# A change to a kernel

A Trainium2 kernel in raw Bass. Each change is traced through the code before it is run; then its result is given, and at the end why.

## The inputs

The reference program's inputs, by name, type and shape:

~~~text
x: float32 [64, 32, 256]
ctx_1024: float32 [64, 257, 256]
mask_Bx1xSxS2_bf0: bool [64, 1, 32, 257]
L0_xattn_q_w: float32 [256, 256]
L0_xattn_q_b: float32 [256]
L0_xattn_k_w: float32 [256, 256]
L0_xattn_k_b: float32 [256]
L0_xattn_v_w: float32 [256, 256]
L0_xattn_v_b: float32 [256]
L0_xattn_o_w: float32 [256, 256]
L0_xattn_o_b: float32 [256]
L0_attn_Wq: float32 [256, 256]
L0_attn_bq: float32 [256]
L0_attn_Wk: float32 [256, 256]
L0_attn_bk: float32 [256]
L0_attn_Wv: float32 [256, 256]
L0_attn_bv: float32 [256]
L0_attn_Wo: float32 [256, 256]
L0_attn_bo: float32 [256]
L0_ffn_weight: float8_e4m3fn [256, 256]
L0_ffn_weight_scale: float32 []
L0_ffn_bias: float32 [256]
L1_xattn_w_q: float32 [256, 256]
L1_xattn_b_q: float32 [256]
L1_xattn_w_k: float32 [256, 256]
L1_xattn_b_k: float32 [256]
L1_xattn_w_v: float32 [256, 256]
L1_xattn_b_v: float32 [256]
L1_xattn_w_o: float32 [256, 256]
L1_xattn_b_o: float32 [256]
L1_attn_gate_w1: float32 [256, 64]
L1_attn_gate_b1: float32 [64]
L1_attn_gate_w2: float32 [64, 32]
L1_attn_gate_b2: float32 [32]
L1_attn_U_w: float32 [256, 32]
L1_attn_V_w: float32 [256, 32]
L1_attn_conv_w: float32 [256, 3]
L1_attn_out_w: float32 [32, 256]
L1_attn_out_b: float32 [256]
L1_ffn_router_w: float32 [256, 8]
L1_ffn_router_b: float32 [8]
L1_ffn_sw1: float32 [256, 512]
L1_ffn_sb1: float32 [512]
L1_ffn_sw2: float32 [512, 256]
L1_ffn_sb2: float32 [256]
L1_ffn_rw1: float32 [8, 256, 512]
L1_ffn_rb1: float32 [8, 512]
L1_ffn_rw2: float32 [8, 512, 256]
L1_ffn_rb2: float32 [8, 256]
~~~

## The kernel

This version passes the check below. Parts that the changes do not touch are left out, as marked.

~~~python
from contextlib import ExitStack
import numpy as np
import concourse.bass as bass
from concourse import mybir
F32 = mybir.dt.float32
F32R = mybir.dt.float32r
BF16 = mybir.dt.bfloat16
I32 = mybir.dt.int32
U8 = mybir.dt.uint8
FP8 = mybir.dt.float8e4
ALU = mybir.AluOpType
ACT = mybir.ActivationFunctionType
AX = mybir.AxisListType
B, S, D = 64, 32, 256
SK = 257
SP = SK + SK % 2
P = 128
NT = B * S // P
BT = P // S
H, DH = 16, 16
G = H // BT
DO = DH + 1
L = BT
LAST = 32
KC = D // P
U = 4
R, GH = 32, 64
E, HID = 8, 512
HM = HID // P
TG = 4
TOP = 2
SLOTS = (TOP * B * S + E * (P - 1)) // P
# ... lines 33 to 36 left out
def build(nc, a):
    with ExitStack() as ctx:
        def sb(name, shape, dt=F32):
            return ctx.enter_context(nc.sbuf_tensor(name, shape, dt))
        def sem(name):
            return ctx.enter_context(nc.semaphore(name))
        x1_weights = ctx.enter_context(ExitStack())
        def x1_sb(name, shape, dt=F32):
            return x1_weights.enter_context(nc.sbuf_tensor(name, shape, dt, side="right"))
        class Scratch(ExitStack):
            def __call__(self, name, shape, dt=F32):
                return self.enter_context(nc.sbuf_tensor(name, shape, dt))
        psum = ctx.enter_context(nc.psum_tensor("psum", [P, 8, 512], F32))
# ... lines 50 to 53 left out
        ident = sb("ident", [P, P])
# ... lines 55 to 65 left out
        def hold(eng, semaphore, count):
            if eng not in passed:
                passed[eng] = sem(f"passed_{len(passed)}")
            eng.wait_ge(semaphore, count)
            eng.sem_inc(passed[eng], 1)
        def link(dve, ins, n=1):
            ins.then_inc(chain, 1)
# ... lines 73 to 84 left out
        def pool_rstd(pool, stats, count, g):
# ... lines 86 to 90 left out
            own = slice(g * U, (g + 1) * U)
# ... lines 92 to 124 left out
        def dve_rstd(dve, n):
# ... lines 126 to 132 left out
            ins = nc.vector.tensor_tensor(r, r, s, ALU.mult)
            ins.then_inc(rstd_ready, 1)
# ... lines 135 to 154 left out
        for name, cross in (("xattn0", True), ("attn0", False)):
            c = Small(name, cross)
            c.weights_loaded, c.bias_product = sem(f"{name}_weights_loaded"), sem(f"{name}_bias_product")
            c.bias_ready, c.qk_bias_loaded = sem(f"{name}_bias_ready"), sem(f"{name}_qk_bias_loaded")
            c.ctx_loaded = [sem(f"{name}_ctx_loaded{u}") for u in range(U if cross else 0)]
# ... lines 160 to 172 left out
        def small_tensor(pe):
            def bias_product(c):
                pe.wait_ge(c.weights_loaded, 16 * 4)
# ... lines 176 to 179 left out
            def step(n, live):
# ... lines 181 to 188 left out
                if live(3):
                    t, u = n(3)
                    pe.wait_ge(sm["pT_ready"], t + 1)
# ... lines 192 to 198 left out
                    mm.then_inc(sm["pv_done"], 1)
# ... lines 200 to 211 left out
                if live(0):
                    t, u = n(0)
                    c = layer(t)
                    kv = sm_cT if c.cross else sm_xT
                    pe.wait_ge(c.weights_loaded, 16 * 4)
# ... lines 217 to 219 left out
                    if c.cross:
                        pe.wait_ge(c.ctx_loaded[u], 16 // U * (t - u) + 16)
# ... lines 222 to 227 left out
                    nc.tensor.matmul(psum[:, QK + t % 2, :], bias_pick[:], c.b_parts[:], start=False, stop=True,
                                     skip_group_check=True).then_inc(sm["qk_done"], 1)
                if live(0):
                    t, u = n(0)
                    c = layer(t)
                    kv = sm_cT if c.cross else sm_xT
# ... lines 234 to 262 left out
        def small_scalar(act):
            nc.scalar.preload_act_table(ACT.Exp)
            act.wait_ge(sm_zeroed, 2)
            def step(n, live):
# ... lines 267 to 275 left out
                if live(0):
# ... lines 277 to 280 left out
                    nc.scalar.activation(sm_xT[:, u, :, :].rearrange("p k s -> p (k s)"), psum[:, XT, 0:D],
                                         ACT.Copy).then_inc(sm["xT_ready"], 1)
                if live(1):
                    t, u = n(1)
                    act.wait_ge(sm["v_done"], t + 1)
                    if t >= U:
                        act.wait_ge(sm["pv_done"], t - U + 1)
                    nc.scalar.activation(sm_v[:, u, :, 0:DH], psum[:, V, 0:D].rearrange("p (h d) -> p h d", d=DH),
                                         ACT.Copy).then_inc(sm["v_ready"], 1)
                if live(4):
                    t, u = n(4)
                    act.wait_ge(sm["oT_done"], t + 1)
                    if t >= U:
                        act.wait_ge(sm["out_done"], t - U + 1)
                    nc.scalar.activation(sm_oT[:, u, :, :].rearrange("p k s -> p (k s)"), psum[:, OUT, 0:D],
                                         ACT.Copy).then_inc(sm["oT_ready"], 1)
                if live(2):
# ... lines 298 to 303 stand in the diff
        def small_vector(dve):
            def bias(c):
                dve.wait_ge(c.bias_product, 1)
                dve.wait_ge(c.weights_loaded, 16 * 4)
                nc.vector.tensor_tensor(c.b_o[:], psum[:, OUT, 0:D], c.b_o[:], ALU.add).then_inc(c.bias_ready, 1)
            bias(smalls[0])
            dve.wait_ge(sm_zeroed, 2)
            heads = lambda v: v.rearrange("p (h d) -> p h d", d=DH)
            def step(n, live):
                if live(4):
                    t, u = n(4)
                    dve.wait_ge(sm["rinv_ready"], t + 1)
                    if t >= U:
                        dve.wait_ge(sm["oT_done"], t - U + 1)
                    nc.vector.tensor_tensor(heads(sm_o[:, u, :]), psum[:, O, 0:H * DO].rearrange("p (h d) -> p h d", d=DO)[:, :, 0:DH],
                                            sm_rinv[:, u, :].unsqueeze(2).broadcast_to([P, H, DH]), ALU.mult).then_inc(sm["o_ready"], 1)
# ... lines 320 to 336 left out
                if live(2):
                    t, u = n(2)
                    dve.wait_ge(sm["scores_done"], t + 1)
                    nc.vector.tensor_reduce(sm_max[:, u, :], psum[:, SC + t % 2, :].rearrange("p (h s) -> p h s", s=S), AX.X,
                                            ALU.max).then_inc(sm["max_ready"], 1)
                if live(3):
                    t, u = n(3)
                    dve.wait_ge(sm["pv_done"], t + 1)
                    nc.vector.reciprocal(sm_rinv[:, u, :], psum[:, O, DH:H * DO:DO]).then_inc(sm["rinv_ready"], 1)
# ... lines 346 to 354 left out
                if live(2):
                    t, u = n(2)
                    dve.wait_ge(sm["max_ready"], t + 1)
                    nc.vector.tensor_tensor(sm_p[:, u, :].rearrange("p (h s) -> p h s", s=S),
                                            psum[:, SC + t % 2, :].rearrange("p (h s) -> p h s", s=S),
                                            sm_max[:, u, :].unsqueeze(2).broadcast_to([P, H, S]), ALU.subtract).then_inc(sm["shifted"], 1)
# ... lines 361 to 381 left out
                if live(2):
                    t, u = n(2)
                    dve.wait_ge(sm["exp_ready"], t + 1)
                    if t >= U:
                        dve.wait_ge(sm["pv_done"], t - U + 1)
                    nc.vector.transpose(sm_pT[:, u, :], sm_p[:, u, :]).then_inc(sm["pT_ready"], 1)
# ... lines 388 to 400 left out
        def small_bias(pool, c):
            def split(ins):
                ins.then_inc(sm["bias_split"], 1)
# ... lines 404 to 406 left out
            low = slice(2 * S, P)
# ... lines 408 to 414 left out
        def small_pool(pool):
# ... lines 416 to 419 left out
            for t in range(len(smalls) * NT):
# ... lines 421 to 425 left out
                if t == 8:
                    small_bias(pool, smalls[1])
                if t >= 10 and t % U == 2 and (t - 10) // U < NT // U + 2:
                    g = (t - 10) // U
# ... lines 430 to 435 stand in the diff
        f8_bits = sb("f8_bits", [P, KC * D], U8)
        f8_w = sb("f8_w", [P, KC, D], BF16)
        f8 = {s: sem(f"ffn0_{s}") for s in (
            "weights_loaded", "w_ready", "norm_ready", "amax_ready", "scale_ready", "inv_ready", "scaled", "exponent_ready",
# ... lines 440 to 444 left out
        def ffn_weights(dve):
            dve.wait_ge(f8["weights_loaded"], 16 * 3)
# ... lines 447 to 474 left out
        def ffn_outputs(dve, i):
# ... lines 476 to 478 left out
                dve.wait_ge(f8["out_done"], U * i + 2 * (u // 2 + 1))
                dve.wait_ge(f8["x_biased"], t + 1)
                nc.vector.scalar_tensor_tensor(out=x[:, t, :], in0=fed(u), scalar=f8_total[:, i % 2, u:u + 1],
                                               in1=x[:, t, :], op0=ALU.mult, op1=ALU.add).then_inc(f8["x_updated"], 1)
# ... lines 483 to 489 stand in the diff
                if i > 0:
                    ffn_magic(dve, i)
                    ffn_outputs(dve, i - 1)
                if i + 1 < ROUNDS:
                    ffn_scales(dve, i + 1)
                for u in range(U):
                    dve.wait_ge(f8["added"], U * i + u + 1)
                    nc.vector.tensor_tensor(f8_q[:, u, :], f8_xn[:, i % 2, u, :], f8_magic[:, u, :], ALU.subtract).then_inc(f8["q_ready"], 1)
# ... lines 498 to 517 left out
        def ffn_tensor(pe, i):
# ... lines 519 to 528 left out
            for v in range(PAIRS):
# ... lines 530 to 532 left out
                for u in range(2 * v, 2 * v + 2):
                    for k in range(KC):
                        mm = nc.tensor.matmul(fed(u), f8_qT[:, u, k, :], f8_w[:, k, :], start=(k == 0), stop=(k == KC - 1),
                                              skip_group_check=True)
# ... lines 537 to 543 left out
        def ffn_scalar(act):
            def scale(i):
                act.wait_ge(f8["inv_ready"], i + 1)
                for u in range(U):
                    v = f8_xn[:, i % 2, u, :]
# ... lines 549 to 554 stand in the diff
                if i > 0:
                    queries_normalise(act, i - 1)
                for v in range(PAIRS):
                    act.wait_ge(f8["qT_done"], U * i + 2 * v + 2)
                    if i > 0:
                        act.wait_ge(f8["out_done"], U * (i - 1) + 2 * v + 2)
                    nc.scalar.activation(f8_qT[:, 2 * v:2 * v + 2, :, :].rearrange("p u k s -> p (u k s)"),
                                         psum[:, v, :].bitcast(BF16)[:, 0:2 * D], ACT.Copy).then_inc(f8["qT_ready"], 2)
# ... lines 563 to 574 left out
        x1_wq = x1_sb("x1_wq", [P, KC, D])
        x1_wk = x1_sb("x1_wk", [P, KC, D])
        x1_wv = x1_sb("x1_wv", [P, KC, D])
        x1_wo = x1_sb("x1_wo", [P, KC, D])
        x1_bq = x1_sb("x1_bq", [P, KC])
# ... lines 580 to 605 stand in the diff
                    pe.wait_ge(x1["xT_ready"], PAIRS * (i - 1) + v + 1)
                for n in range(2):
                    for k in range(KC):
                        mm = nc.tensor.transpose(psum[:, 4 + v, (n * KC + k) * P:(n * KC + k + 1) * P],
                                                 x1_xn[:, 2 * v + n, k * P:(k + 1) * P], ident[:])
                mm.then_inc(x1["xT_done"], 1)
            pe.wait_ge(x1["xT_ready"], PAIRS * (i + 1))
# ... lines 613 to 621 left out
        def queries_normalise(act, i):
            group_ready(act, "xattn1", i)
            if i > 0:
                act.wait_ge(x1["xT_done"], PAIRS * i)
# ... lines 626 to 629 left out
        def queries_scalar(act, i):
            if i > 0:
                act.wait_ge(x1["q_done"], KC * i)
            for v in range(PAIRS):
                act.wait_ge(x1["xT_done"], PAIRS * i + v + 1)
                nc.scalar.activation(x1_xT[:, :, v * 2 * P:(v + 1) * 2 * P].rearrange("p k (u s) -> p k u s", u=2),
                                     psum[:, 4 + v, :].rearrange("p (u k s) -> p k u s", u=2, k=KC), ACT.Copy).then_inc(x1["xT_ready"], 1)
# ... lines 637 to 640 left out
        def context_high(act, t, par, k):
            act.wait_ge(x1["ctx_loaded"], 16 * (t + 1))
            nc.scalar.activation(x1_cs[par][0][:, k, :], x1_ctx[:, k, :], ACT.Copy).then_inc(x1["ctx_high"], 1)
        def mask(act, t, par):
            act.wait_ge(x1["mask_loaded"], 16 * (t + 1))
# ... lines 646 to 654 stand in the diff
        def kv_bank(n):
            return psum[:, n % 2, :]
        def place(kind, b=0):
            return next(n for n, (k, bb, _) in enumerate(PIECES) if (k, bb) == (kind, b))
        def kv_count(n, t):
            return len(PIECES) // 2 * (t + 1) + n // 2 - (LEAD // 2 - 1)
        def kv_free(eng, n, t):
            eng.wait_ge(x1[f"kv{n % 2}_free"], kv_count(n, t))
        def kv_done(eng, n, t):
            eng.wait_ge(x1[f"kv{n % 2}_done"], kv_count(n, t))
        def kv_taken(eng, n, t):
            eng.wait_ge(x1[f"kv{n % 2}_free"], kv_count(n, t) + 1)
# ... lines 667 to 677 left out
        def exact(out, pairs, first, last, **kw):
            for n, (v, w) in enumerate(pairs):
                mm = nc.tensor.matmul(out, v, w, start=(first and n == 0), stop=(last and n == len(pairs) - 1), **kw)
            return mm
        def parts(v, w):
# ... lines 683 to 690 stand in the diff
            kind, b, whose = PIECES[n]
            kv_free(pe, n, t)
            if kind == "none" or not there:
                pe.sem_inc(x1[f"kv{n % 2}_done"], 1)
                pe.sem_inc(x1[f"kv{n % 2}_free"], 1)
                return
            ct = x1_cs[(par + 1) % 2 if whose == 1 else par]
# ... lines 698 to 708 stand in the diff
                               k == 0, k == KC - 1)
            elif kind == "v":
                for c0 in range(2):
                    cols = slice(b * SP + c0 * P, b * SP + (c0 + 1) * P)
                    for k in range(KC):
# ... lines 714 to 720 stand in the diff
                    mm = nc.tensor.matmul(out[:, 0:D], x1_oT[:, k * P:(k + 1) * P], x1_wo[:, k, :],
                                          start=(k == 0), stop=(k == KC - 1))
            mm.then_inc(x1[f"kv{n % 2}_done"], 1)
        def x1_tensor(pe):
            pe.wait_ge(f8["x_updated"], NT)
            def piece(n, t, par, there):
                x1_piece(pe, n, t, par, there)
            def scores(t, par, b):
                for m in range(KC):
                    kv_taken(pe, place(f"k{m}", b), t - (b == 0))
                if b == 0:
                    pe.wait_ge(x1["q_spread"], t + 1)
                if not (isinstance(t, int) and t + b == 0):
                    pe.wait_ge(x1["max_ready"], J * t + G * b)
                for m in range(KC):
                    for rg in range(G):
                        rows = slice(32 * rg, 32 * rg + 32)
# ... lines 738 to 740 left out
            def turn(t, b, c):
# ... lines 742 to 744 left out
                pe.wait_ge(x1["exp_ready"], J * t + G * b + CB * (c + 1))
                if not (isinstance(n, int) and n == 0):
                    pe.wait_ge(x1["pT_ready"], n)
# ... lines 748 to 751 left out
                mm.then_inc(x1["pT_done"], 1)
            def values(t, b, c):
                pe.wait_ge(x1["pT_ready"], 2 * BT * t + 2 * b + c + 1)
                if c == 0:
                    kv_taken(pe, place("v", b), t - (b == 0))
                    if b == 0 and not (isinstance(t, int) and t == 0):
                        pe.wait_ge(x1["heads_ready"], t)
                for r in range(CB):
                    rg = CB * c + r
                    n = column(b, rg)
                    for k in range(2):
                        for j in range(L):
                            mm = nc.tensor.matmul(psum[S * j:S * (j + 1), 7, n * DH:(n + 1) * DH], x1_pT[:, c, r, k, j * S:(j + 1) * S],
                                                  x1_v[:, b % 2, k, (j * G + rg) * DH:(j * G + rg + 1) * DH],
                                                  start=(b == 0 and rg == 0 and k == 0), stop=False, skip_group_check=True)
# ... lines 767 to 775 stand in the diff
                for b in range(BT):
                    if own:
                        scores(t, par, b)
                    if b == 0:
                        piece(0, t, par, before)
                        if before:
                            values(t - 1, BT - 1, 1)
                    elif own:
                        values(t, b - 1, 1)
                    here = own if b < BT - 1 else after
                    k = place("k0", (b + 1) % BT)
                    piece(k, t, par, here)
                    if b == 0 and before:
                        last_key(t)
                    piece(k + 1, t, par, here)
                    if own:
                        turn(t, b, 0)
# ... lines 793 to 807 stand in the diff
                nc.scalar.activation(x1_v[:, b % 2, :, :].rearrange("p c n -> p (c n)"), kv_bank(n),
                                     ACT.Copy).then_inc(x1[f"kv{n % 2}_free"], 1)
            take_values(place("v", 0), -1)
            def tile(t, par, before, own, after):
                for b in range(BT):
# ... lines 813 to 824 stand in the diff
                            nc.scalar.activation(x1_p[:, n, :], x1_s[:, rg, :], ACT.Exp, bias=x1_nmax[:, par, n:n + 1], scale=-1.0,
                                                 accum_out=x1_sum[:, par, n:n + 1]).then_inc(x1["exp_ready"], 1)
                    if after and b in (0, 1):
                        context_high(act, t + 1, 1 - par, b)
                    if after and b == 2:
                        mask(act, t + 1, 1 - par)
                    if own if b < BT - 1 else after:
                        take_values(place("v", (b + 1) % BT), t)
            x1_tiles(act, tile)
        def x1_vector(dve):
            def take_keys(b, t):
                for m in range(KC):
                    n = place(f"k{m}", b)
                    kv_done(dve, n, t)
                    nc.vector.tensor_scalar(x1_k[:, b % 2, m, :], kv_bank(n)[:, 0:SP], x1_bk[:, m:m + 1], None,
                                            ALU.add).then_inc(x1[f"kv{n % 2}_free"], 1)
            take_keys(0, -1)
            def tile(t, par, before, own, after):
                for b in range(BT):
                    if own:
                        if b == 0:
                            dve.wait_ge(x1["mask_ready"], 1 + t + 1)
                        hold(dve, x1["scores_done"], BT * t + b + 1)
                        for rg in range(G):
# ... lines 849 to 851 left out
                            nc.vector.tensor_tensor_reduce(out=x1_s[:, rg, :], in0=psum[:, 2 + rg, 0:SK], in1=x1_mask[par][:, b, :], scale=1.0,
                                                           scalar=-2 * MASKED, op0=ALU.add, op1=ALU.min,
                                                           accum_out=x1_nmax[:, par, n:n + 1]).then_inc(x1["max_ready"], 1)
                    if b == 0 and before:
                        dve.wait_ge(x1["exp_ready"], J * t)
                        nmax, rinv = x1_nmax[:, 1 - par, :], x1_rinv[:]
                        nc.vector.tensor_scalar(x1_void[:], nmax, 1e10, 0.0, ALU.mult, ALU.mult)
                        nc.vector.reciprocal(rinv, x1_sum[:, 1 - par, :]).then_inc(x1["rinv_ready"], 1)
                        dve.wait_ge(x1["rinv_ready"], 2 * t - 1)
                        nc.vector.tensor_tensor(rinv, rinv, x1_void[:], ALU.add).then_inc(x1["rinv_ready"], 1)
                    if own if b < BT - 1 else after:
                        take_keys((b + 1) % BT, t)
                    if b == 0 and before:
                        dve.wait_ge(x1["rinv_ready"], 2 * t)
                        dve.wait_ge(x1["last_done"], t)
                        nc.vector.tensor_tensor(x1_o[:].rearrange("p (n d) -> p n d", d=DH),
                                                psum[:, 7, 0:D].rearrange("p (n d) -> p n d", d=DH),
                                                x1_rinv[:].unsqueeze(2).broadcast_to([P, J, DH]), ALU.mult).then_inc(x1["heads_ready"], 1)
                    for c in range(2):
                        if b == 1 and c == 1 and before:
# ... lines 872 to 875 left out
                            nc.vector.tensor_tensor(row, kv_bank(n)[:, 0:D], row, ALU.add).then_inc(x1[f"kv{n % 2}_free"], 1)
# ... lines 877 to 879 left out
                        dve.wait_ge(x1["pT_done"], n + 1)
                        if not (isinstance(n, int) and n < 2):
                            dve.wait_ge(x1["pv_done"], n - 1)
                        nc.vector.tensor_copy(x1_pT[:, c].rearrange("p r k s -> p (r k s)"), psum[:, 6, :]).then_inc(x1["pT_ready"], 1)
                    if b == 0 and before:
                        dve.wait_ge(x1["heads_ready"], t)
                        nc.vector.transpose(x1_oT[:], x1_o[:]).then_inc(x1["oT_ready"], 1)
                    if b == BT - 1 and before:
                        n = place("out")
                        hold(dve, x1[f"kv{n % 2}_free"], kv_count(n, t) + 1)
                        nc.vector.bn_stats(bn_out[:, bass.ds(t - 1, 1), :].rearrange("p o c -> p (o c)"),
                                           x[:, bass.ds(t - 1, 1), :].rearrange("p o c -> p (o c)")).then_inc(x1["stats_ready"], 1)
# ... lines 892 to 898 stand in the diff
                nc.gpsimd.tensor_tensor(low[:], w[:], high[:].bitcast(F32), ALU.subtract).then_inc(x1["w_split"], 1)
        def x1_context(eng, t, par):
            high, low = x1_cs[par]
            eng.wait_ge(x1["ctx_high"], KC * (t + 1))
            eng.tensor_tensor(low[:], x1_ctx[:], high[:].bitcast(F32), ALU.subtract).then_inc(x1["ctx_split"], 1)
        def x1_queries(pool, t, par):
            if isinstance(t, int) and t == 0:
                pool.wait_ge(x1["q_ready"], KC)
            for half in range(2):
                for m in range(KC):
                    ins = nc.gpsimd.tensor_tensor(x1_qs[:, par, m, :, half * S:(half + 1) * S],
# ... lines 910 to 917 stand in the diff
            def tile(t, par, before, own, after):
                if after:
                    if before:
                        pool.wait_ge(x1["scores_done"], BT * t + 1)
                    x1_context(pool, t + 1, 1 - par)
                    x1_queries(pool, t + 1, 1 - par)
# ... lines 924 to 939 stand in the diff
        mx_b1 = sb("mx_b1", [GH, 1])
        mx_w2 = sb("mx_w2", [GH, R])
        mx_b2 = sb("mx_b2", [GH + R, 1])
        mx_conv = sb("mx_conv", [P, KC, 3])
# ... lines 944 to 946 left out
        mx = {s: sem(f"mix1_{s}") for s in (
            "weights_loaded", "taps_ready", "bias_ready", "norm_ready", "xT_done", "xT_ready", "huv_done", "h_ready",
# ... lines 949 to 951 left out
        def mix_vector(dve):
            dve.wait_ge(mx["weights_loaded"], 16 * 8)
# ... lines 954 to 987 left out
        def mix_tensor(pe):
            pe.wait_ge(mx["weights_loaded"], 16 * 8)
# ... lines 990 to 997 left out
            for i in range(ROUNDS):
# ... lines 999 to 1016 left out
                for u in range(U):
                    nc.tensor.matmul(bank(u, 0)[:, 0:D], mx_glob[on_u, u * P:(u + 1) * P], mx_wo[on_u, :], start=False, stop=True,
                                     skip_group_check=True).then_inc(mx["out_done"], 1)
        def mix_scalar(act):
# ... lines 1021 to 1023 left out
            def take(i):
                for u in range(U):
                    act.wait_ge(mx["xT_done"], U * i + (u // 2 + 1) * 2)
                    for j, (s0, s1) in enumerate(((0, S - 1), (0, S), (1, S))):
                        src = turned(u).rearrange("p (k b s) -> p k b s", k=KC, b=BT)
                        dst = mx_xT[i % 2][:, j, :, 1 + u * P:1 + (u + 1) * P].rearrange("p k (b s) -> p k b s", b=BT)
                        ins = nc.scalar.activation(dst[:, :, :, s0:s1], src[:, :, :, s0:s1], ACT.Copy)
                    ins.then_inc(mx["xT_ready"], 1)
# ... lines 1032 to 1057 left out
        me_rows = nc.dram_tensor("moe1_rows", (NT * P, D), F32).ap()
# ... lines 1059 to 1066 left out
        def moe_prep_vector(dve):
            dve.wait_ge(me["weights_loaded"], 16 * 14)
# ... lines 1069 to 1071 left out
        def moe_prep_tensor(pe):
            pe.wait_ge(me["weights_loaded"], 16 * 14)
# ... lines 1074 to 1093 left out
        def moe_prep_scalar(act):
            act_sqrt(act, "moe1")
            def turn(i):
                for v in range(PAIRS):
                    n = PAIRS * i + v
                    ready(act, "xT_done", n + 1)
                    nc.scalar.activation(me_xT[:, :, n * 2 * P:(n + 1) * 2 * P].rearrange("p k (u s) -> p k u s", u=2),
                                         turned_tokens(i, v).rearrange("p (u k s) -> p k u s", u=2, k=KC),
                                         ACT.Copy).then_inc(me["xT_ready"], 1)
# ... lines 1103 to 1105 left out
            nc.scalar.activation(me_pr[:], me_pr[:], ACT.Exp).then_inc(me["exp_ready"], 1)
        def moe_gates(dve):
# ... lines 1108 to 1111 left out
            nc.vector.tensor_tensor(me_pr[:], me_pr[:], me_st[:].unsqueeze(2).broadcast_to(wide), ALU.subtract).then_inc(me["logits_read"], 1)
            dve.wait_ge(me["exp_ready"], 1)
# ... lines 1114 to 1129 left out
        def moe_slots(dve):
            ready(dve, "counted", 1)
            wide = [P, E, NT]
            before, count = (counts(k).rearrange("p (e t) -> p e t", e=E) for k in range(2))
# ... lines 1134 to 1151 left out
            place = [P, TOP * NT, SLOTS]
            nc.vector.tensor_tensor(me_at, me_high[:].unsqueeze(2).broadcast_to(place),
                                    me_first[:].unsqueeze(1).broadcast_to(place), ALU.is_equal).then_inc(me["high_ready"], 1)
# ... lines 1155 to 1166 left out
        def tokens_here(c):
            here = [P, NT, P]
            n = slice(c * NT, (c + 1) * NT)
            nc.vector.tensor_tensor(me_here[:, n, :], me_low[:, n].unsqueeze(2).broadcast_to(here),
                              me_lane[:].unsqueeze(1).broadcast_to(here), ALU.is_equal).then_inc(me["here_ready"], 1)
# ... lines 1172 to 1245 left out
        def tokens_place(act):
            ready(act, "high_ready", 1)
            nc.scalar.activation(me_place[:, :, 0], me_at, ACT.Copy, scale=me_row1[:, 0:1]).then_inc(me["place_ready"], 1)
# ... lines 1249 to 1272 left out
        def slot_tensor(pe):
# ... lines 1274 to 1286 left out
            for i in range(SLOTS + 1):
# ... lines 1288 to 1307 left out
                own = e
                if i + 1 < SLOTS:
                    e = expert_of(pe, i + 1)
        def slot_scalar(act):
            def turn(i):
# ... lines 1313 to 1315 left out
                nc.scalar.activation(me_sT[:, i % 2].rearrange("p k s -> p (k s)"), psum[:, 4 + i % 2, 0:D], ACT.Copy).then_inc(me["sT_ready"], 1)
# ... lines 1317 to 1319 left out
            for i in range(SLOTS):
# ... lines 1321 to 1326 left out
                for m in range(HM):
                    ins = nc.scalar.activation(me_hT[:, i % 2, m, :], psum[:, i % 2, m * P:(m + 1) * P], ACT.Gelu,
                                               bias=me_eb1[:, bass.ds(e, 1), m:m + 1].rearrange("p e m -> p (e m)"))
                ins.then_inc(me["s_h_ready"], 1)
# ... lines 1331 to 1357 left out
        def moe_pool(pool):
            pool.wait_ge(me["weights_loaded"], 16 * 14)
# ... lines 1360 to 1377 left out
        def moe_sync(sp):
# ... lines 1379 to 1382 left out
            for dst, src in ((me_keep, "keep"), (me_one, "one"), (me_first, "first"), (me_count, "count"), (me_lane, "lane"),
                             (me_tile, "tile"), (me_spare, "spare"), (me_row1, "row1"), (me_again, "again")):
                sp.dma_start(dst[:], a[f"moe1_{src}"]).then_inc(me["weights_loaded"], 16)
# ... lines 1386 to 1389 left out
            rows = me_rows.rearrange("(t p) c -> p t c", p=P)
            for gr in range(NG):
                ready(sp, "norm_ready", TG * (gr + 1))
                sp.dma_start(rows[:, TG * gr:TG * (gr + 1), :], me_xn[:, TG * gr:TG * (gr + 1), :]).then_inc(me["rows_written"], 16)
# ... lines 1394 to 1407 left out
        with Scratch() as scratch:
# ... lines 1409 to 1432 left out
            sm_k = scratch("sm_k", [P, 2, H // 2, 4, DH])
# ... lines 1434 to 1442 left out
        with Scratch() as scratch:
            x1_p = scratch("x1_p", [P, J, SK])
            x1_k = scratch("x1_k", [P, 2, KC, SP])
            x1_s = scratch("x1_s", [P, G, SK])
# ... lines 1447 to 1463 stand in the diff
            mx_taps = scratch("mx_taps", [P, KC, 3, P])
            mx_xT = [scratch(f"mx_xT{n}", [P, 3, KC, U * P + 2]) for n in range(2)]
            mx_h = scratch("mx_h", [GH, U * P])
            mx_gate = scratch("mx_gate", [GH + R, U * P])
# ... lines 1468 to 1528 left out
        def _(sp):
# ... lines 1530 to 1535 left out
            for c in smalls:
                sp.dma_start(c.b_qk[:], a[f"{c.name}_b_qk"]).then_inc(c.qk_bias_loaded, 16)
                for w, dst in (("w_qkv", c.w_qkv), ("w_o", c.w_o), ("b_v", c.b_v), ("b_o", c.b_o)):
                    sp.dma_start(dst[:], a[f"{c.name}_{w}"]).then_inc(c.weights_loaded, 16)
                if c.cross:
                    for u in range(U):
                        sp.dma_start(sm_cT[:, u], a["ctx32"][u]).then_inc(c.ctx_loaded[u], 16)
            sp.dma_start(f8_bits[:], a["ffn0_w"]).then_inc(f8["weights_loaded"], 16)
            sp.dma_start(f8_ws[:], a["ffn0_ws"]).then_inc(f8["weights_loaded"], 16)
            sp.dma_start(f8_bias[:], a["ffn0_bias"]).then_inc(f8["weights_loaded"], 16)
            c = small["xattn0"]
            for t in range(U, NT):
# ... lines 1548 to 1554 stand in the diff
                sp.dma_start(dst, a[f"mix1_{src}"]).then_inc(mx["weights_loaded"], 16)
            for dst, src in ((me_ws, "ws"), (me_b1, "b1"), (me_b2, "b2"), (me_rw, "rw"), (me_rb, "rb")):
                sp.dma_start(dst[:], a[f"moe1_{src}"]).then_inc(me["weights_loaded"], 16)
            sp.dma_start(x1_ctx[:], a["ctx"][0]).then_inc(x1["ctx_loaded"], 16)
            sp.dma_start(x1_mask8[:], a["mask"][0]).then_inc(x1["mask_loaded"], 16)
            with sp.Fori(1, NT) as t:
                hold(sp, x1["ctx_split"], t)
                sp.dma_start(x1_ctx[:], a["ctx"][t]).then_inc(x1["ctx_loaded"], 16)
                hold(sp, x1["mask_ready"], 1 + t)
                sp.dma_start(x1_mask8[:], a["mask"][t]).then_inc(x1["mask_loaded"], 16)
            moe_sync(sp)
        @block.tensor
        def _(pe):
            pe.wait_ge(consts_loaded, 16 * 8)
# ... lines 1569 to 1574 stand in the diff
                    queries_tensor(pe, i - 1)
            x1_first_pieces(pe)
            queries_tensor(pe, ROUNDS - 1)
            x1_tensor(pe)
            mix_tensor(pe)
# ... lines 1580 to 1620 left out
        def _(pool):
            pool.sem_inc(x1["mask_ready"], 1)
# ... lines 1623 to 1628 left out
            nc.gpsimd.tensor_copy(ident_b[:], ident[:]).then_inc(consts_cast, 1)
            nc.gpsimd.tensor_copy(causal_b[:], causal[:]).then_inc(consts_cast, 1)
            nc.gpsimd.tensor_copy(bias_pick[:], bias_rows[:].broadcast_to([P, P])).then_inc(consts_cast, 1)
# ... lines 1632 to 1636 left out
def layout(inputs):
    f = {k: np.asarray(v) for k, v in inputs.items()}
    out = {}
    rows = lambda w: np.ascontiguousarray(w.reshape(KC, P, -1).transpose(1, 0, 2))
    wide = lambda v: np.ascontiguousarray(np.broadcast_to(v.reshape(1, -1), (P, v.size)))
    half = np.array([h * DH + d for h in range(H) for d in list(range(0, DH, 2)) + list(range(1, DH, 2))])
    out["x"] = f["x"].reshape(B * S, D)
    ctx = f["ctx_1024"].reshape(NT, BT, SK, KC, P).transpose(0, 4, 3, 1, 2)
# ... lines 1645 to 1651 stand in the diff
    out["mask"] = np.ascontiguousarray(np.broadcast_to(masks, (NT, L, S, BT, SK))).reshape(NT, P, BT * SK)
    for name, q, k, v, o, perm in (
            ("xattn0", "L0_xattn_q", "L0_xattn_k", "L0_xattn_v", "L0_xattn_o", slice(None)),
            ("attn0", "q", "k", "v", "o", half)):
        if name == "xattn0":
# ... lines 1657 to 1661 left out
        out[f"{name}_w_qkv"] = rows(np.concatenate([w[0][:, perm], w[1][:, perm], w[2]], axis=1))
        out[f"{name}_w_o"] = rows(w[3])
        out[f"{name}_b_qk"] = wide(np.concatenate([b[0][perm], b[1][perm]]))
# ... lines 1665 to 1698 left out
    out["moe1_one"] = np.ones((P, E), np.float32)
    out["moe1_first"] = wide(P * np.arange(SLOTS, dtype=np.float32))
    out["moe1_lane"] = wide(np.arange(P, dtype=np.float32))
    out["moe1_tile"] = wide(P * np.arange(TOP * NT, dtype=np.float32))
    out["moe1_spare"] = (P * (TOP * NT + np.arange(SLOTS))[None] + np.arange(P)[:, None]).astype(np.float32)
    out["moe1_row1"] = (1 + np.arange(P, dtype=np.float32)).reshape(P, 1)
    out["moe1_count"] = np.stack([np.triu(np.ones((P, P), np.float32), 1), np.ones((P, P), np.float32)], axis=1)
    p = np.arange(P)
    out["ident"] = np.eye(P, dtype=np.float32)
    out["eps"] = np.full((P, 1), EPS, np.float32)
    out["bias_rows"] = (p[:, None] % S + (p[:, None] >= 3 * S) == 0).astype(np.float32)
    freqs = 1.0 / 10000.0 ** (np.arange(DH // 2) / (DH // 2))
    ang = (p % S)[:, None] * freqs[None]
# ... lines 1712 to 1719 stand in the diff
def kernel(**inputs):
    import concourse.bacc as bacc
    from concourse.bass_utils import run_bass_kernel_spmd
    arrays = layout(inputs)
    nc = bacc.Bacc("TRN2", target_bir_lowering=False, num_devices=1)
    args = {}
    for name, v in arrays.items():
        args[name] = nc.dram_tensor(f"in_{name}", v.shape, mybir.dt.from_np(v.dtype), kind="ExternalInput").ap()
    args["out"] = nc.dram_tensor("out_x", (B * S, D), F32, kind="ExternalOutput").ap()
    build(nc, args)
    r = run_bass_kernel_spmd(nc, [{f"in_{k}": v for k, v in arrays.items()}], core_ids=[0])
    return r.results[0]["out_x"].reshape(B, S, D)
~~~

## The check

Each version is built for the chip and then run in the instruction-level simulator with its race detector on. The run must end, and the outputs must be finite and agree with the reference within bounds. A version can fail by a data race, a semaphore race, a deadlock, NaN or inf, wrong values, a read of memory that it has not written, or a refusal by the build. The simulator fills memory that was never written with NaN and refuses most reads of bytes that still belong to an earlier tile.

## Change 1, to the kernel above

~~~diff
--- before.py
+++ after.py
@@ -298,6 +298,10 @@
                     t, u = n(2)
                     act.wait_ge(sm["shifted"], t + 1)
                     nc.scalar.activation(sm_p[:, u, :], sm_p[:, u, :], ACT.Exp, scale=DH ** -0.5).then_inc(sm["exp_ready"], 1)
+                if n(0)[0] == 20:
+                    act.wait_ge(x1["weights_loaded"], 16 * 9)
+                    nc.scalar.activation(x1_cls[0][:].rearrange("p k c -> p (k c)"), x1_cl[:].rearrange("p k c -> p (k c)"),
+                                         ACT.Copy).then_inc(x1["last_high"], 1)
                 if n(0)[0] == len(smalls) * NT + 1:
                     ffn_normalise(act, 0)
             steps(4, step)
@@ -430,6 +434,9 @@
                     pool_rstd(pool, sm["stats_ready"], U * (g + 1), g % (NT // U))
                 if t == 20:
                     x1_pool_weights(pool)
+                if t == 23:
+                    pool.wait_ge(x1["last_high"], 1)
+                    nc.gpsimd.tensor_tensor(x1_cls[1][:], x1_cl[:], x1_cls[0][:].bitcast(F32), ALU.subtract).then_inc(x1["last_split"], 1)
         PAIRS = U // 2
         f8_bias = sb("f8_bias", [P, D])
         f8_ws = sb("f8_ws", [P, 1])
@@ -483,7 +490,7 @@
             for u in range(U):
                 row_stats(dve, U * i + u, f8["x_updated"], U * i + u + 1, f8["stats_ready"])
         def ffn_vector(dve):
-            dve.wait_ge(x1["weights_loaded"], 16 * 8)
+            dve.wait_ge(x1["weights_loaded"], 16 * 9)
             dve.wait_ge(x1["bias_product"], 1)
             nc.vector.tensor_tensor(x1_bo[:], psum[:, 6, 0:D], x1_bo[:], ALU.add).then_inc(x1["bias_ready"], 1)
             for i in range(ROUNDS):
@@ -549,6 +556,7 @@
                     nc.scalar.activation(v, v, ACT.Identity, scale=f8_inv[:, u:u + 1]).then_inc(f8["scaled"], 1)
             scale(0)
             ffn_normalise(act, 1)
+            x1_last_scalar(act)
             for i in range(ROUNDS):
                 if i + 1 < ROUNDS:
                     scale(i + 1)
@@ -580,26 +588,45 @@
         x1_bk = x1_sb("x1_bk", [P, KC])
         x1_bv = x1_sb("x1_bv", [P, KC, P])
         x1_bo = x1_sb("x1_bo", [P, D])
-        x1_ctx = x1_sb("x1_ctx", [P, KC, BT * SP + LAST])
+        x1_ctx = x1_sb("x1_ctx", [P, KC, BT * SP])
+        x1_cl = x1_sb("x1_cl", [P, KC, NT * LAST])
+        x1_cls = [x1_sb(f"x1_cl{n}", [P, KC, NT * LAST], F32R) for n in ("h", "l")]
+        x1_vl = x1_sb("x1_vl", [P, NT // U, D])
         x1_mask8 = x1_sb("x1_mask8", [P, BT * SK], U8)
         x1_wks = [x1_sb(f"x1_wk{n}", [P, KC, D], F32R) for n in ("h", "l")]
         x1_wvs = [x1_sb(f"x1_wv{n}", [P, KC, D], F32R) for n in ("h", "l")]
-        row_pick = x1_sb("row_pick", [LAST, D])
+        row_pick = x1_sb("row_pick", [P, D])
         half_scale = x1_sb("half_scale", [P, 2])
         x1 = {s: sem(f"xattn1_{s}") for s in (
             "weights_loaded", "bias_product", "bias_ready", "norm_ready", "xT_done", "xT_ready", "q_done", "q_ready",
-            "zeroed", "w_split", "ctx_loaded", "ctx_high", "ctx_split", "mask_loaded", "mask_ready",
+            "w_split", "ctx_loaded", "ctx_high", "ctx_split", "mask_loaded", "mask_ready",
             "q_spread", "kv0_done", "kv1_done", "kv0_free", "kv1_free", "scores_done",
-            "max_ready", "exp_ready", "pT_done", "pT_ready", "pv_done", "last_done", "vlbd_ready", "rinv_ready",
+            "max_ready", "exp_ready", "pT_done", "pT_ready", "pv_done", "last_done", "vlbd_ready", "rinv_ready", "last_high", "last_split", "vl_done", "vl_ready",
             "heads_ready", "oT_ready", "x_biased", "stats_ready")}
         J = BT * G
         def x1_bias_product(pe):
-            pe.wait_ge(x1["weights_loaded"], 16 * 8)
+            pe.wait_ge(x1["weights_loaded"], 16 * 9)
             pe.wait_ge(sm["o_ready"], len(smalls) * NT)
             for k in range(KC):
                 mm = nc.tensor.matmul(psum[:, 6, 0:D], x1_bv[:, k, :], x1_wo[:, k, :], start=(k == 0), stop=(k == KC - 1))
             mm.then_inc(x1["bias_product"], 1)
+        def vl_bank(g):
+            return psum[:, 4 + g // 2, g % 2 * D:(g % 2 + 1) * D]
+        def x1_last_values(pe):
+            pe.wait_ge(x1["last_split"], 1)
+            pe.wait_ge(x1["w_split"], 4)
+            for g in range(NT // U):
+                for k in range(KC):
+                    mm = exact(vl_bank(g), parts([c[:, k, g * P:(g + 1) * P] for c in x1_cls], [w[:, k, :] for w in x1_wvs]),
+                               k == 0, k == KC - 1)
+                mm.then_inc(x1["vl_done"], 1)
+        def x1_last_scalar(act):
+            for g in range(NT // U):
+                act.wait_ge(x1["vl_done"], g + 1)
+                nc.scalar.activation(x1_vl[:, g, :], vl_bank(g), ACT.Copy).then_inc(x1["vl_ready"], 1)
         def queries_tensor(pe, i):
+            if i == 0:
+                pe.wait_ge(x1["vl_ready"], NT // U)
             for v in range(PAIRS):
                 pe.wait_ge(x1["norm_ready"], U * i + 2 * v + 2)
                 if i > 0:
@@ -646,9 +673,9 @@
             nc.scalar.activation(x1_mask[par][:].rearrange("p b s -> p (b s)"), x1_mask8[:], ACT.Copy, scale=-MASKED).then_inc(x1["mask_ready"], 1)
         PIECES = [("plT", 0, -1), ("k0", 1, 0), ("k1", 1, 0), ("v", 1, 0),
                   ("k0", 2, 0), ("k1", 2, 0), ("v", 2, 0), ("out", 0, -1),
-                  ("k0", 3, 0), ("k1", 3, 0), ("v", 3, 0), ("vl", 0, 0),
-                  ("k0", 0, 1), ("k1", 0, 1), ("v", 0, 1), ("none", 0, 0)]
-        LEAD = 12
+                  ("k0", 3, 0), ("k1", 3, 0), ("v", 3, 0),
+                  ("k0", 0, 1), ("k1", 0, 1), ("v", 0, 1)]
+        LEAD = 11
         CB = BT // 2
         def column(b, rg):
             return (rg // CB) * 2 * BT + b * CB + rg % CB
@@ -683,8 +710,9 @@
             return ((v[0], w[0]), (v[0], w[1]), (v[1], w[0]))
         def x1_first_pieces(pe):
             pe.wait_ge(x1["w_split"], 4)
-            for k in range(2):
+            for k in ((LEAD - 1) % 2, 0, 1):
                 pe.sem_inc(x1[f"kv{k}_free"], 1)
+            pe.sem_inc(x1[f"kv{(LEAD - 1) % 2}_done"], 1)
             for n in range(LEAD, len(PIECES)):
                 x1_piece(pe, n, -1, 1, True)
         def x1_piece(pe, n, t, par, there):
@@ -698,11 +726,7 @@
             out = kv_bank(n)
             if kind == "k0" and b == 0:
                 pe.wait_ge(x1["ctx_split"], t + 1 + 1)
-            if kind == "vl":
-                for k in range(KC):
-                    mm = exact(out[0:LAST, 0:D], parts([c[:, k, BT * SP:] for c in ct], [w[:, k, :] for w in x1_wvs]),
-                               k == 0, k == KC - 1)
-            elif kind in ("k0", "k1"):
+            if kind in ("k0", "k1"):
                 m = slice(int(kind[1]) * P, int(kind[1]) * P + P)
                 for k in range(KC):
                     mm = exact(out[:, 0:SP], parts([w[:, k, m] for w in x1_wks], [c[:, k, b * SP:(b + 1) * SP] for c in ct]),
@@ -714,7 +738,8 @@
                         mm = exact(out[:, c0 * D:(c0 + 1) * D], parts([c[:, k, cols] for c in ct], [w[:, k, :] for w in x1_wvs]),
                                    k == 0, k == KC - 1, skip_group_check=True)
             elif kind == "plT":
-                mm = nc.tensor.transpose(out[0:J, 0:P], x1_p[:, :, SK - 1], ident[:])
+                low = LAST * ((t - 1) % U)
+                mm = nc.tensor.matmul(out[low:low + J, 0:P], x1_p[:, :, SK - 1], ident[:], start=True, stop=True, skip_group_check=True)
             elif kind == "out":
                 pe.wait_ge(x1["oT_ready"], t + 1 + whose)
                 for k in range(KC):
@@ -767,9 +792,10 @@
                 mm.then_inc(x1["pv_done"], 1)
             def last_key(t):
                 kv_taken(pe, place("plT"), t)
-                hold(pe, x1["vlbd_ready"], t)
+                pe.wait_ge(x1["vlbd_ready"], (t - 1) // U + 1)
+                rows = slice(LAST * ((t - 1) % U), LAST * ((t - 1) % U + 1))
                 for j in range(L):
-                    mm = nc.tensor.matmul(psum[S * j:S * (j + 1), 7, 0:D], x1_plT[:, j * S:(j + 1) * S], x1_vlbd[:, j, :],
+                    mm = nc.tensor.matmul(psum[S * j:S * (j + 1), 7, 0:D], x1_plT[rows, j * S:(j + 1) * S], x1_vlbd[rows, (t - 1) // U, j, :],
                                           start=False, stop=True, skip_group_check=True)
                 mm.then_inc(x1["last_done"], 1)
             def tile(t, par, before, own, after):
@@ -793,15 +819,12 @@
                     piece(k + 2, t, par, here)
                     if b == 1:
                         piece(place("out"), t, par, before)
-                    elif b > 1:
-                        piece(k + 3, t, par, own)
                     if own:
                         turn(t, b, 1)
                         values(t, b, 0)
             x1_tiles(pe, tile)
         def x1_scalar(act):
             nc.scalar.preload_act_table(ACT.Exp)
-            act.wait_ge(x1["zeroed"], 1)
             def take_values(n, t):
                 b = PIECES[n][1]
                 kv_done(act, n, t)
@@ -813,12 +836,8 @@
                     if b == 0 and before:
                         n = place("plT")
                         kv_done(act, n, t)
-                        nc.scalar.activation(x1_plT[0:J, :], kv_bank(n)[0:J, 0:P], ACT.Copy).then_inc(x1[f"kv{n % 2}_free"], 1)
+                        nc.scalar.activation(x1_plT[:], kv_bank(n)[:, 0:P], ACT.Copy).then_inc(x1[f"kv{n % 2}_free"], 1)
                     if own:
-                        if b == BT - 1:
-                            n = place("vl")
-                            kv_done(act, n, t)
-                            nc.scalar.activation(x1_vl[:], kv_bank(n)[0:LAST, 0:D], ACT.Copy).then_inc(x1[f"kv{n % 2}_free"], 1)
                         for rg in range(G):
                             n = column(b, rg)
                             act.wait_ge(x1["max_ready"], J * t + G * b + rg + 1)
@@ -892,7 +911,7 @@
             x1_tiles(dve, tile)
             dve.wait_ge(x1["stats_ready"], NT)
         def x1_pool_weights(pool):
-            pool.wait_ge(x1["weights_loaded"], 16 * 8)
+            pool.wait_ge(x1["weights_loaded"], 16 * 9)
             for w, (high, low) in ((x1_wk, x1_wks), (x1_wv, x1_wvs)):
                 nc.gpsimd.tensor_copy(high[:], w[:]).then_inc(x1["w_split"], 1)
                 pool.wait_ge(x1["w_split"], 1 if w is x1_wk else 3)
@@ -910,8 +929,17 @@
                                                   x1_qT[:, m, bass.ds(t * P, P)].rearrange("p (b s) -> p b s", s=S),
                                                   half_scale[:, half:half + 1].unsqueeze(2).broadcast_to([P, BT, S]), ALU.mult)
             ins.then_inc(x1["q_spread"], 1)
+        def last_rows(pool):
+            pool.wait_ge(x1["vl_ready"], NT // U)
+            shape = [P, 2, BT, 2 * DH]
+            for g in range(NT // U):
+                for j in range(L):
+                    ins = nc.gpsimd.tensor_tensor(
+                        x1_vlbd[:, g, j, :].rearrange("p (c b r) -> p c b r", c=2, b=BT),
+                        x1_vl[:, g, j * 2 * 2 * DH:(j + 1) * 2 * 2 * DH].rearrange("p (c r) -> p c r", c=2).unsqueeze(2).broadcast_to(shape),
+                        row_pick[:].rearrange("p (c b r) -> p c b r", c=2, b=BT), ALU.mult)
+                ins.then_inc(x1["vlbd_ready"], 1)
         def x1_pool(pool):
-            nc.gpsimd.memset(x1_plT[:], 0.0).then_inc(x1["zeroed"], 1)
             pool.wait_ge(x1["bias_ready"], 1)
             pool.wait_ge(x1["norm_ready"], NT)
             pool.wait_ge(x1["q_ready"], KC * NT // U)
@@ -924,16 +952,8 @@
                 if own:
                     row = x[:, bass.ds(t, 1), :].rearrange("p o c -> p (o c)")
                     nc.gpsimd.tensor_tensor(row, row, x1_bo[:], ALU.add).then_inc(x1["x_biased"], 1)
-                    if before:
-                        pool.wait_ge(x1["last_done"], t)
-                    kv_taken(pool, place("vl"), t)
-                    shape = [LAST, 2, BT, 2 * DH]
-                    for j in range(L):
-                        ins = nc.gpsimd.tensor_tensor(
-                            x1_vlbd[:, j, :].rearrange("p (c b r) -> p c b r", c=2, b=BT),
-                            x1_vl[:, j * 2 * 2 * DH:(j + 1) * 2 * 2 * DH].rearrange("p (c r) -> p c r", c=2).unsqueeze(2).broadcast_to(shape),
-                            row_pick[:].rearrange("p (c b r) -> p c b r", c=2, b=BT), ALU.mult)
-                    ins.then_inc(x1["vlbd_ready"], 1)
+                    if not before:
+                        last_rows(pool)
             x1_tiles(pool, tile)
         on_u, on_v = slice(GH, GH + R), slice(GH + R, GH + 2 * R)
         mx_w = sb("mx_w", [P, KC, GH + 2 * R])
@@ -1447,17 +1467,16 @@
             x1_xT = scratch("x1_xT", [P, KC, U * P])
             x1_qT = scratch("x1_qT", [P, KC, NT * P])
             x1_mask = [scratch(f"x1_mask{n}", [P, BT, SK], BF16) for n in range(2)]
-            x1_cs = [[scratch(f"x1_ctx{par}{n}", [P, KC, BT * SP + LAST], F32R) for n in ("h", "l")] for par in range(2)]
+            x1_cs = [[scratch(f"x1_ctx{par}{n}", [P, KC, BT * SP], F32R) for n in ("h", "l")] for par in range(2)]
             x1_qs = scratch("x1_qs", [P, 2, KC, BT, 2 * S])
             x1_v = scratch("x1_v", [P, 2, 2, D])
-            x1_vl = scratch("x1_vl", [LAST, D])
-            x1_vlbd = scratch("x1_vlbd", [LAST, L, D])
+            x1_vlbd = scratch("x1_vlbd", [P, NT // U, L, D])
             x1_nmax = scratch("x1_nmax", [P, 2, J])
             x1_sum = scratch("x1_sum", [P, 2, J])
             x1_rinv = scratch("x1_rinv", [P, J])
             x1_void = scratch("x1_void", [P, J])
             x1_pT = scratch("x1_pT", [P, 2, 2, 2, P])
-            x1_plT = scratch("x1_plT", [LAST, P])
+            x1_plT = scratch("x1_plT", [P, P])
             x1_o = scratch("x1_o", [P, D])
             x1_oT = scratch("x1_oT", [P, D])
         with Scratch() as scratch:
@@ -1548,7 +1567,7 @@
                 sp.wait_ge(sm["v_done"], t - U + 1)
                 sp.dma_start(sm_cT[:, t % U], a["ctx32"][t]).then_inc(c.ctx_loaded[t % U], 16)
             for dst, src in ((x1_wq, "wq"), (x1_wk, "wk"), (x1_wv, "wv"), (x1_wo, "wo"), (x1_bq, "bq"), (x1_bk, "bk"),
-                             (x1_bv, "bv"), (x1_bo, "bo")):
+                             (x1_bv, "bv"), (x1_bo, "bo"), (x1_cl, "cl")):
                 sp.dma_start(dst[:], a[f"xattn1_{src}"]).then_inc(x1["weights_loaded"], 16)
             for dst, src in ((mx_w[:], "w"), (mx_b1[:], "b1"), (mx_w2[:], "w2"), (mx_b2[on_u, :], "b2"), (mx_conv[:], "conv"),
                              (mx_wo[on_u, :], "wo"), (mx_bo[:], "bo"), (mx_keep[on_v, :], "keep")):
@@ -1569,6 +1588,7 @@
             pe.wait_ge(consts_cast, 3)
             small_tensor(pe)
             x1_bias_product(pe)
+            x1_last_values(pe)
             for i in range(ROUNDS):
                 ffn_tensor(pe, i)
                 if i > 0:
@@ -1645,7 +1665,8 @@
     pairs = np.concatenate([ctx, ctx[..., 2 * SK - SP:SK]], axis=-1)
     order = [b for _ in range(2) for b in range(BT) for _ in range(2)]
     last = ctx[..., SK - 1][..., order * (LAST // len(order))]
-    out["ctx"] = np.concatenate([pairs.reshape(NT, P, KC, BT * SP), last], axis=-1)
+    out["ctx"] = pairs.reshape(NT, P, KC, BT * SP)
+    out["xattn1_cl"] = last.transpose(1, 2, 0, 3).reshape(P, KC, NT * LAST)
     out["ctx32"] = np.ascontiguousarray(
         ctx[..., :S].reshape(NT, P, KC, BT * S))
     masks = f["mask_Bx1xSxS2_bf0"].reshape(NT, 1, BT, S, SK).transpose(0, 1, 3, 2, 4)
@@ -1712,8 +1733,8 @@
     out["rope_cos"] = np.concatenate([np.cos(ang), np.cos(ang)], 1).astype(np.float32)
     out["rope_sin"] = np.concatenate([-np.sin(ang), np.sin(ang)], 1).astype(np.float32)
     out["causal"] = np.where(np.arange(S)[None] > (p % S)[:, None], CAUSAL, 0.0).astype(np.float32)
-    out["row_pick"] = np.zeros((LAST, D), np.float32)
-    out["row_pick"][0:BT * G] = np.repeat(np.eye(BT * G, dtype=np.float32), DH, axis=1)
+    one = np.repeat(np.eye(BT * G, dtype=np.float32), DH, axis=1)
+    out["row_pick"] = np.concatenate([one, np.zeros((LAST - BT * G, D), np.float32)] * U)
     out["half_scale"] = (((p[:, None] // DH) % 2 == np.arange(2)[None]) * -DH ** -0.5).astype(np.float32)
     out["mix1_keep"] = np.ascontiguousarray(np.broadcast_to((np.arange(U * P) % S != 0).astype(np.float32), (R, U * P)))
     return {k: np.ascontiguousarray(v) for k, v in out.items()}
~~~

### Trace

1. Hunks in order.
- `small_scalar` copies `x1_cl` to `x1_cls[0]` at step 20 (`last_high`).
- `small_pool` forms `x1_cls[1]` at t == 23 (`last_split`).
- The weight waits go from 16*8 to 16*9.
- `ffn_scalar` gains `x1_last_scalar`, which reads PSUM banks 4 and 5 into `x1_vl`.
- The allocations add `x1_cl`, `x1_cls` and `x1_vl`, shrink `x1_ctx`, and make `row_pick` [P, D].
- `x1_last_values` writes banks 4 and 5. `queries_tensor` waits for `vl_ready`.
- `PIECES` goes from 16 to 14 entries, and `LEAD` to 11. The initial increments change.
- `plT` becomes a matmul into partitions `low:low+J`. `last_key` picks `rows`.
- `x1_plT` loses its memset and is copied whole. `last_rows` builds all of `x1_vlbd` once.
- Scratch sizes, the DMA list and the host layout follow.

2. Constants: BT = 4, G = 4, J = 16, NT = 16, U = 4, LAST = 32, KC = 2. `PIECES` is 0 plT, 1-3 for b=1, 4-6 for b=2, 7 out, 8-10 for b=3, 11-13 for b=0.

3. Do the bank counters still agree? `kv_count` = 7(t+1) + n//2 - 4. At t = -1, n = 11 (bank 1) needs 1, n = 12 (bank 0) needs 2, and n = 13 (bank 1) needs 2. The prologue loop over (0, 0, 1) gives kv0_free = 2 and kv1_free = 1, and the extra increment gives kv0_done = 1. After n = 12, kv0_done is 2, as its consumer requires. At t = 0, n = 0 needs free 3, which `take_keys` of piece 12 supplies. Piece 1 needs 3 on bank 1, which the taking of piece 13 supplies. In the middle, piece 7 at t = 5 needs 42+3-4 = 41 and piece 9 needs 42, adjacent on bank 1. Piece 12 at t = 0 needs 9 and piece 0 at t = 1 needs 10. The numbering is consecutive.

4. Does PE issue them in that order? b=0 issues 0, 1, 2, 3. b=1 has k = 4 and issues 4, 5, 6, 7. b=2 issues 8, 9, 10, and b=3 issues 11, 12, 13. Every piece appears once, so dropping the `k + 3` branch matches the removed `vl` and `none`. Piece 12 waits for ACT to take piece 10, which ACT does at the end of b=2. Piece 2 waits for ACT's plT copy, the first act of ACT's b=0. No cycle appears here.

5. The new operands of the split: `x1_cl` is the ninth DMA on `weights_loaded`, and every shown wait for it asks for 16*9. ACT waits for that count at step 20. The SP queue reaches the DMA after `v_done` 12, which earlier small steps give. The pool waits for `last_high` at t = 23, after its own t = 20 work, and ACT's copy at step 20 does not wait for anything the pool does past that point in the printed lines. `x1_cls[1]` is complete at `last_split`, which PE waits for.

6. Layout: `last` is (NT, P, KC, 32), transposed to (P, KC, NT, 32), so column 32t + r is row r of tile t. Group g of 128 columns gives partition 32(t%4) + r in `x1_vl[:, g]`. At `last_key(t)`, tile t-1 is read at rows 32((t-1)%4), group (t-1)//4. For t = 1 that is rows 0-31, g = 0. For t = 6 it is rows 32-63, g = 1. For t = 16 it is rows 96-127, g = 3. These agree. `row_pick` repeats 16 unit rows and 16 zero rows four times.

7. `x1_plT` without its memset: ACT reads all 128 partitions of bank 0 columns 0:128, of which PE wrote 16. The rest hold piece 12 of the preceding tile, written through `out[:, 0:SP]`, so they are finite and initialised. Rows 16-31 of the chosen quadrant meet zero rows of `x1_vlbd`, so the product is zero. That closes on the zeros in `row_pick`.

8. Is `t` legal in `low` and `rows`? Several lines test `isinstance(t, int)`, so `t` can be a loop value, and a partition start would then depend on a register. `x1_tiles` is left out, so whether it unrolls for PE cannot be seen. This stays an open risk for the build.

9. Space: +16 KiB for the new right-side tensors, +12 KiB for `x1_vlbd`, about 2 KiB less in `x1_cs` and the old `x1_vl`. The total cannot be formed from the printed lines.

10. Banks 4 and 5 in the new phase. `vl_bank(g)` is `psum[:, 4 + g // 2, g % 2 * D:...]`. g = 0 is bank 4 columns 0:256, and g = 1 is bank 4 columns 256:512. g = 2 and 3 share bank 5 likewise. PE runs g = 0 (6 matmuls, if `parts` gives three pairs), increments `vl_done` to 1, and goes straight on to g = 1 with no wait. ACT executes `act.wait_ge(x1["vl_done"], g + 1)`, so for g = 0 it is released at 1 and reads bank 4 on all partitions while PE may be writing bank 4 for g = 1. The Trainium skill's page "PSUM — Partial Sum Buffer" says that two engines on one bank and quadrant collide even at disjoint columns, with wrong data for the reader.

11. Could something else order that read after g = 1? Before it, ACT does `scale(0)`, which waits for `inv_ready`, and `ffn_normalise(act, 1)`. The DVE side waits for `x1["bias_product"]`, an increment that PE makes before `x1_last_values`. The printed lines hold no wait for a PE increment later than that. The pair `x1_last_scalar` g = 0 read and g = 1 write is therefore unordered. The same holds for g = 2 and g = 3 in bank 5, where ACT waits for 3 and PE still writes for 4.

12. Contrast with other shared banks: `ffn_outputs` waits for `U * i + 2 * (u // 2 + 1)`, `qT_done` is awaited as `2 * v + 2`, and `mx["xT_done"]` as `(u // 2 + 1) * 2`. Each waits for both tenants of a bank before reading. The new wait does not.

13. Further on: `queries_tensor` for i = 0 waits for `vl_ready` 4 before transposing into banks 4 and 5, so that reuse is closed. `last_rows` waits for `vl_ready` 4 too. `last_key` waits for `(t - 1) // U + 1` of the four `vlbd_ready` increments, and `x1_vlbd` is never rewritten, so removing the `last_done` wait is sound.

14. Weighing: values, counters and layout hold. The shared-bank read against the next group's write has no ordering in the printed lines and is the concrete fault. A build refusal over the partition start at a loop value, or over space, would be met earlier but rests on unseen lines. The forecast is a PSUM bank conflict between PE and ACT on bank 4.

Verdict before the run: it fails with a data race (chance of passing: 17 in 100).

### Result

The version failed with a data race.

~~~text
PsumBankConflict: PSUM bank conflict (core 0): Activation READ(psum) and the earlier PE WRITE(psum) both use PSUM bank 4, partitions 0-31, and nothing orders them: the earlier instruction is PE instruction #3538 and engine Activation is only synchronized with PE instructions through #3532.
Prior Instruction I-4253 :  PE Matmult out=[dt.float32@psum_set+2304:[[4096, 128], [1, 256]]] in=[dt.float32r@x1_wvh_set+256:[[512, 128], [1, 256]], dt.float32r@x1_cll_set+640:[[1024, 128], [1, 128]]] start_tensor_calc=False stop_tensor_calc=True tile_size=(128, 128) tile_position=(0, 0)  update:S[xattn1_vl_done]++1
Current Instruction I-13235 : ACT Activation wait:S[xattn1_vl_done]>=1 out=[dt.float32@x1_vl_set:[[1024, 128], [1, 256]]] in=[dt.float32@psum_set+2048:[[4096, 128], [1, 256]], 0, 1, 0] func=ActivationFunctionType.Copy  update:S[xattn1_vl_ready]++1
~~~

## Trying a fix

Step 10 found it: PE #3538 is the last of group 1's six matmuls (offset 2304, bank 4 column 256), while `xattn1_vl_done` >= 1 covers only group 0, through #3532. The wait in `x1_last_scalar` must count both groups of each bank, 2 then 4.

~~~diff
--- before.py
+++ after.py
@@ -623,5 +623,5 @@
         def x1_last_scalar(act):
             for g in range(NT // U):
-                act.wait_ge(x1["vl_done"], g + 1)
+                act.wait_ge(x1["vl_done"], (g // 2 + 1) * 2)
                 nc.scalar.activation(x1_vl[:, g, :], vl_bank(g), ACT.Copy).then_inc(x1["vl_ready"], 1)
         def queries_tensor(pe, i):
~~~

Groups 0 and 1 now wait for 2, groups 2 and 3 for 4, so both writers of a bank have finished before ACT reads it. PE makes four increments without waiting for these reads, so no cycle arises. The build has succeeded, which settles space and loop-valued starts. Unrun code remains: the whole-bank `plT` copy, the row slices of `last_key`, and the counters of the shortened `PIECES`. Passing is likely. Chance of passing: 77 in 100.

The patched version passed the check.

The pass bears out that the raised count removes the fault. By the code, the only order it adds is that ACT's read of a bank's first group follows PE's writes of that bank's second group. The patched version was not run on a chip. "must count both groups" is too strong: the order may also go the other way, with PE waiting on `vl_ready` for the read of the even group before it writes the odd one; that version was not run. "whole-bank `plT` copy" is false: `kv_bank(n)[:, 0:P]` takes 128 of 512 columns, on all partitions.

## Why change 1 failed

The deciding rule comes from the message's bank check and the Trainium skill's page "PSUM — Partial Sum Buffer": two engines may not access one bank and quadrant at once, whatever the columns.

On a chip the same overlap, where timing produces it, raises `PSUM_COLLISION`, and the page measures mostly wrong data for the reader. This kernel was not run on a chip. These lines are new, so the earlier passing kernel had no such pair.

The trace in hindsight. The forecast before the change was run was right: step 10 decided it, and step 11 found nothing that orders the pair. A detail of step 7 is false: it says that the rest of bank 0 holds piece 12 of the preceding tile. For the last tile's `plT` (t = 16) piece 12 was skipped, because `here` is `after` at b = 3 and no tile follows. The bytes there are from piece 10, a `v` piece that also wrote all 128 partitions, so the conclusion of step 7 stands.

Step 8 rested on the left-out `x1_tiles`, and step 9 on an unprinted space total. The first run reached the simulator, so the build refused neither. The pass of the patched version, which keeps the `low` and `rows` lines, also clears the piece counters of step 3, the layout of step 6 and the `x1_plT` bytes of step 7 for the check. The bank 5 case that step 11 adds was not reported, since the first run stopped at bank 4. The patched wait closes it too, by asking for 4 before groups 2 and 3 are read.

To carry over. When two engines use one PSUM bank and quadrant, even at disjoint columns, look for an order between every two of their accesses. Where two matmul groups share a bank and quadrant that another engine evacuates, a wait that counts only the group being read leaves a later group's writes unordered: either the reader waits for those writes too, or they wait for the read.
